# First attention's weighted values: the later key tile kept in single fp32 buffers and multiplied in one fp32 matmul, with the hi/lo split kept only for the earlier key tile

A Trainium2 kernel in raw Bass, reviewed for correctness before it was run.

## The reference

~~~python
import numpy as np
import jax
import jax.numpy as jnp
def _softmax(x, axis=-1):
    return jax.nn.softmax(x, axis=axis)
def _gelu(x):
    return jax.nn.gelu(x, approximate=True)
def _silu(x):
    return jax.nn.silu(x)
def _sigmoid(x):
    return jax.nn.sigmoid(x)
def _layernorm(x, axis=-1, eps=1e-05):
    m = jnp.mean(x, axis=axis, keepdims=True)
    v = jnp.var(x, axis=axis, keepdims=True)
    return (x - m) / jnp.sqrt(v + eps)
def _scatter_add(tgt, idx, src, axis=0):
    return tgt.at[idx].add(src)
def _segment_sum(src, seg, n):
    return jax.ops.segment_sum(src, seg, n)
kernel_name = 'mk_macaron_d2_jaxref_r8_cb1164'
def setup_inputs(seed: int=0):
    np.random.seed(seed)
    _w = jnp.asarray
    def _L0_attn_setup():
        import jax, jax.numpy as jnp
        import numpy as np
        B, S, D = (2, 128, 512)
        H, KVH, HD = (32, 8, 128)
        GROUPS = H // KVH
        LAT, LH = (128, 32)
        THETA = 10000.0
        SCALE = 1.0 / float(np.sqrt(HD))
        def _rope_cos_sin(seq_len, head_dim, theta):
            inv_freq = 1.0 / theta ** (jnp.arange(0, head_dim, 2, dtype=jnp.float32) / head_dim)
            t = jnp.arange(seq_len, dtype=jnp.float32)
            freqs = jnp.outer(t, inv_freq)
            emb = jnp.concatenate([freqs, freqs], axis=-1)
            return (jnp.cos(emb), jnp.sin(emb))
        def _rotate_half(x):
            h = x.shape[-1] // 2
            return jnp.concatenate([-x[..., h:], x[..., :h]], axis=-1)
        def _apply_rope(x, cos, sin):
            return x * cos[None, None] + _rotate_half(x) * sin[None, None]
        def _causal_attn(q, k, v, scale):
            s = jnp.einsum('bhqd,bhkd->bhqk', q, k) * scale
            mask = jnp.tril(jnp.ones((q.shape[2], k.shape[2]), dtype=bool))
            s = jnp.where(mask[None, None], s, jnp.finfo(s.dtype).min)
            p = jax.nn.softmax(s, axis=-1)
            return jnp.einsum('bhqk,bhkd->bhqd', p, v)
        key = jax.random.key(seed)
        ks = jax.random.split(key, 9)
        sd = 0.02
        mk = lambda k, shape: jax.random.normal(k, shape, dtype=jnp.float32) * sd
        return {'hidden_states': jax.random.normal(ks[0], (B, S, D), dtype=jnp.float32), 'w_q': mk(ks[1], (D, H * HD)), 'w_k': mk(ks[2], (D, KVH * HD)), 'w_v': mk(ks[3], (D, KVH * HD)), 'w_o': mk(ks[4], (H * HD, D)), 'w_lq': mk(ks[5], (D, LAT)), 'w_lk': mk(ks[6], (LAT, LH * HD)), 'w_lv': mk(ks[7], (D, LH * HD)), 'w_lo': mk(ks[8], (LH * HD, D))}
    _L0_attn_in = _L0_attn_setup()
    def _L0_ffn_setup():
        import jax, jax.numpy as jnp
        import numpy as np
        M = 512
        K = 512
        def _make_2to4_mask(key, shape):
            scores = jax.random.normal(key, shape)
            g = scores.reshape(shape[0], shape[1] // 4, 4)
            rank = jnp.argsort(jnp.argsort(-jnp.abs(g), axis=-1), axis=-1)
            return (rank < 2).reshape(shape).astype(jnp.float32)
        key = jax.random.key(seed)
        k_x, k_w12, k_b12, k_w3, k_b3, k_m = jax.random.split(key, 6)
        x = jax.random.normal(k_x, (4, 256, K), dtype=jnp.float32)
        w12_dense = jax.random.normal(k_w12, (2 * M, K), dtype=jnp.float32) * (1.0 / np.sqrt(K))
        mask12 = _make_2to4_mask(k_m, (2 * M, K))
        w12 = w12_dense * mask12
        b12 = jax.random.normal(k_b12, (2 * M,), dtype=jnp.float32) * 0.01
        w3 = jax.random.normal(k_w3, (M, M), dtype=jnp.float32) * (1.0 / np.sqrt(M))
        b3 = jax.random.normal(k_b3, (M,), dtype=jnp.float32) * 0.01
        return {'x': x, 'w12': w12, 'b12': b12, 'w3': w3, 'b3': b3}
    _L0_ffn_in = _L0_ffn_setup()
    def _L1_attn_setup():
        import jax, jax.numpy as jnp
        import numpy as np
        B, S, E, H = (2, 256, 512, 32)
        D = E // H
        ROPE_BASE = 10000.0
        MASK_VAL = -66504.0
        def _rope(x, cos, sin):
            x1, x2 = jnp.split(x, 2, axis=-1)
            return jnp.concatenate([x1 * cos - x2 * sin, x2 * cos + x1 * sin], axis=-1)
        key = jax.random.key(seed)
        k1, k2, k3, k4, k5 = jax.random.split(key, 5)
        return {'hidden_states': jax.random.normal(k1, (B, S, E), dtype=jnp.float32), 'qkv_w': jax.random.normal(k2, (E, 3 * E), dtype=jnp.float32) * 0.02, 'qkv_b': jax.random.normal(k3, (3 * E,), dtype=jnp.float32) * 0.02, 'out_w': jax.random.normal(k4, (E, E), dtype=jnp.float32) * 0.02, 'out_b': jax.random.normal(k5, (E,), dtype=jnp.float32) * 0.02}
    _L1_attn_in = _L1_attn_setup()
    def _L1_ffn_setup():
        import jax, jax.numpy as jnp
        import numpy as np
        HIDDEN = 512
        INTER = 1376
        RANK = 128
        B, S = (2, 256)
        key = jax.random.key(seed)
        ks = jax.random.split(key, 7)
        sc = 0.02
        return {'x': jax.random.normal(ks[0], (B, S, HIDDEN), dtype=jnp.float32), 'U1': jax.random.normal(ks[1], (HIDDEN, RANK), dtype=jnp.float32) * sc, 'V1': jax.random.normal(ks[2], (RANK, 2 * INTER), dtype=jnp.float32) * sc, 'U2': jax.random.normal(ks[3], (INTER, RANK), dtype=jnp.float32) * sc, 'V2': jax.random.normal(ks[4], (RANK, HIDDEN), dtype=jnp.float32) * sc, 'b1': jax.random.normal(ks[5], (2 * INTER,), dtype=jnp.float32) * sc, 'b2': jax.random.normal(ks[6], (HIDDEN,), dtype=jnp.float32) * sc}
    _L1_ffn_in = _L1_ffn_setup()
    _d = {'L0_attn_hidden_states': _L0_attn_in['hidden_states'], 'L0_attn_w_q': _L0_attn_in['w_q'], 'L0_attn_w_k': _L0_attn_in['w_k'], 'L0_attn_w_v': _L0_attn_in['w_v'], 'L0_attn_w_o': _L0_attn_in['w_o'], 'L0_attn_w_lq': _L0_attn_in['w_lq'], 'L0_attn_w_lk': _L0_attn_in['w_lk'], 'L0_attn_w_lv': _L0_attn_in['w_lv'], 'L0_attn_w_lo': _L0_attn_in['w_lo'], 'L0_ffn_w12': _L0_ffn_in['w12'], 'L0_ffn_b12': _L0_ffn_in['b12'], 'L0_ffn_w3': _L0_ffn_in['w3'], 'L0_ffn_b3': _L0_ffn_in['b3'], 'L1_attn_qkv_w': _L1_attn_in['qkv_w'], 'L1_attn_qkv_b': _L1_attn_in['qkv_b'], 'L1_attn_out_w': _L1_attn_in['out_w'], 'L1_attn_out_b': _L1_attn_in['out_b'], 'L1_ffn_U1': _L1_ffn_in['U1'], 'L1_ffn_V1': _L1_ffn_in['V1'], 'L1_ffn_U2': _L1_ffn_in['U2'], 'L1_ffn_V2': _L1_ffn_in['V2'], 'L1_ffn_b1': _L1_ffn_in['b1'], 'L1_ffn_b2': _L1_ffn_in['b2']}
    _x0 = _d['L0_attn_hidden_states']
    _d['L0_attn_hidden_states'] = jax.random.normal(jax.random.fold_in(jax.random.key(seed), 1), (4, 256, 512), dtype=_x0.dtype)
    del _x0
    return _d
def reference(L0_attn_hidden_states, L0_attn_w_q, L0_attn_w_k, L0_attn_w_v, L0_attn_w_o, L0_attn_w_lq, L0_attn_w_lk, L0_attn_w_lv, L0_attn_w_lo, L0_ffn_w12, L0_ffn_b12, L0_ffn_w3, L0_ffn_b3, L1_attn_qkv_w, L1_attn_qkv_b, L1_attn_out_w, L1_attn_out_b, L1_ffn_U1, L1_ffn_V1, L1_ffn_U2, L1_ffn_V2, L1_ffn_b1, L1_ffn_b2):
    def _L0_attn_ref(hidden_states, w_q, w_k, w_v, w_o, w_lq, w_lk, w_lv, w_lo):
        import jax, jax.numpy as jnp
        import numpy as np
        B, S, D = (2, 128, 512)
        H, KVH, HD = (32, 8, 128)
        GROUPS = H // KVH
        LAT, LH = (128, 32)
        THETA = 10000.0
        SCALE = 1.0 / float(np.sqrt(HD))
        def _rope_cos_sin(seq_len, head_dim, theta):
            inv_freq = 1.0 / theta ** (jnp.arange(0, head_dim, 2, dtype=jnp.float32) / head_dim)
            t = jnp.arange(seq_len, dtype=jnp.float32)
            freqs = jnp.outer(t, inv_freq)
            emb = jnp.concatenate([freqs, freqs], axis=-1)
            return (jnp.cos(emb), jnp.sin(emb))
        def _rotate_half(x):
            h = x.shape[-1] // 2
            return jnp.concatenate([-x[..., h:], x[..., :h]], axis=-1)
        def _apply_rope(x, cos, sin):
            return x * cos[None, None] + _rotate_half(x) * sin[None, None]
        def _causal_attn(q, k, v, scale):
            s = jnp.einsum('bhqd,bhkd->bhqk', q, k) * scale
            mask = jnp.tril(jnp.ones((q.shape[2], k.shape[2]), dtype=bool))
            s = jnp.where(mask[None, None], s, jnp.finfo(s.dtype).min)
            p = jax.nn.softmax(s, axis=-1)
            return jnp.einsum('bhqk,bhkd->bhqd', p, v)
        x = hidden_states
        bsz, q_len, _ = x.shape
        q = (x @ w_q).reshape(bsz, q_len, H, HD).transpose(0, 2, 1, 3)
        k = (x @ w_k).reshape(bsz, q_len, KVH, HD).transpose(0, 2, 1, 3)
        v = (x @ w_v).reshape(bsz, q_len, KVH, HD).transpose(0, 2, 1, 3)
        lq = x @ w_lq
        lk = (lq @ w_lk).reshape(bsz, q_len, LH, HD).transpose(0, 2, 1, 3)
        lv = (x @ w_lv).reshape(bsz, q_len, LH, HD).transpose(0, 2, 1, 3)
        cos, sin = _rope_cos_sin(q_len, HD, THETA)
        q = _apply_rope(q, cos, sin)
        k = _apply_rope(k, cos, sin)
        lk = _apply_rope(lk, cos, sin)
        k = jnp.repeat(k, GROUPS, axis=1)
        v = jnp.repeat(v, GROUPS, axis=1)
        attn = _causal_attn(q, k, v, SCALE)
        lat = _causal_attn(q, lk, lv, SCALE)
        attn = attn.transpose(0, 2, 1, 3).reshape(bsz, q_len, H * HD)
        lat = lat.transpose(0, 2, 1, 3).reshape(bsz, q_len, LH * HD)
        return attn @ w_o + lat @ w_lo
    def _L0_ffn_ref(x, w12, b12, w3, b3):
        import jax, jax.numpy as jnp
        import numpy as np
        M = 512
        K = 512
        def _make_2to4_mask(key, shape):
            scores = jax.random.normal(key, shape)
            g = scores.reshape(shape[0], shape[1] // 4, 4)
            rank = jnp.argsort(jnp.argsort(-jnp.abs(g), axis=-1), axis=-1)
            return (rank < 2).reshape(shape).astype(jnp.float32)
        x12 = jnp.einsum('bsk,mk->bsm', x, w12) + b12
        x1, x2 = jnp.split(x12, 2, axis=-1)
        x4 = jax.nn.silu(x1) * x2
        return jnp.einsum('bsm,nm->bsn', x4, w3) + b3
    def _L1_attn_ref(hidden_states, qkv_w, qkv_b, out_w, out_b):
        import jax, jax.numpy as jnp
        import numpy as np
        B, S, E, H = (2, 256, 512, 32)
        D = E // H
        ROPE_BASE = 10000.0
        MASK_VAL = -66504.0
        def _rope(x, cos, sin):
            x1, x2 = jnp.split(x, 2, axis=-1)
            return jnp.concatenate([x1 * cos - x2 * sin, x2 * cos + x1 * sin], axis=-1)
        b, s, e = hidden_states.shape
        qkv = hidden_states @ qkv_w + qkv_b
        q, k, v = jnp.split(qkv, 3, axis=-1)
        q = q.reshape(b, s, H, D)
        k = k.reshape(b, s, H, D)
        v = v.reshape(b, s, H, D)
        half = D // 2
        inv_freq = 1.0 / ROPE_BASE ** (jnp.arange(0, half, dtype=jnp.float32) / half)
        ang = jnp.arange(s, dtype=jnp.float32)[:, None] * inv_freq[None, :]
        cos = jnp.cos(ang)[None, :, None, :]
        sin = jnp.sin(ang)[None, :, None, :]
        q = _rope(q, cos, sin)
        k = _rope(k, cos, sin)
        scale = 1.0 / jnp.sqrt(jnp.asarray(D, dtype=hidden_states.dtype))
        scores = jnp.einsum('bqhd,bkhd->bhqk', q, k) * scale
        causal = jnp.tril(jnp.ones((s, s), dtype=scores.dtype))
        scores = scores + (1.0 - causal) * MASK_VAL
        probs = jax.nn.softmax(scores, axis=-1)
        ctx = jnp.einsum('bhqk,bkhd->bqhd', probs, v).reshape(b, s, e)
        return ctx @ out_w + out_b
    def _L1_ffn_ref(x, U1, V1, U2, V2, b1, b2):
        import jax, jax.numpy as jnp
        import numpy as np
        HIDDEN = 512
        INTER = 1376
        RANK = 128
        B, S = (2, 256)
        P = jnp.einsum('bsh,hr->bsr', x, U1)
        H = jnp.einsum('bsr,rf->bsf', P, V1) + b1
        gate, up = (H[..., :INTER], H[..., INTER:])
        act = jax.nn.silu(gate) * up
        Z = jnp.einsum('bsi,ir->bsr', act, U2)
        out = jnp.einsum('bsr,rh->bsh', Z, V2) + b2
        return out
    x = L0_attn_hidden_states
    x = x + 0.5 * _L0_ffn_ref(_layernorm(x, axis=-1), L0_ffn_w12, L0_ffn_b12, L0_ffn_w3, L0_ffn_b3)
    x = x + _L0_attn_ref(_layernorm(x, axis=-1), L0_attn_w_q, L0_attn_w_k, L0_attn_w_v, L0_attn_w_o, L0_attn_w_lq, L0_attn_w_lk, L0_attn_w_lv, L0_attn_w_lo)
    x = x + 0.5 * _L0_ffn_ref(_layernorm(x, axis=-1), L0_ffn_w12, L0_ffn_b12, L0_ffn_w3, L0_ffn_b3)
    x = x + 0.5 * _L1_ffn_ref(_layernorm(x, axis=-1), L1_ffn_U1, L1_ffn_V1, L1_ffn_U2, L1_ffn_V2, L1_ffn_b1, L1_ffn_b2)
    x = x + _L1_attn_ref(_layernorm(x, axis=-1), L1_attn_qkv_w, L1_attn_qkv_b, L1_attn_out_w, L1_attn_out_b)
    x = x + 0.5 * _L1_ffn_ref(_layernorm(x, axis=-1), L1_ffn_U1, L1_ffn_V1, L1_ffn_U2, L1_ffn_V2, L1_ffn_b1, L1_ffn_b2)
    return x
_drawn_inputs = setup_inputs
def setup_inputs(seed=0):
    import zlib
    import numpy as np
    out = dict(_drawn_inputs(seed))
    spreads = {}
    factors = {'L0_attn_w_q': 3.59,
     'L0_attn_w_k': 3.68,
     'L0_attn_w_lq': 8.0,
     'L0_attn_w_lk': 8.0,
     'L0_ffn_b12': 8.0,
     'L0_ffn_b3': 5.642,
     'L1_attn_qkv_b': 54.528,
     'L1_attn_out_b': 200.0,
     'L1_ffn_U1': 8.0,
     'L1_ffn_V1': 8.0,
     'L1_ffn_U2': 8.0,
     'L1_ffn_V2': 8.0,
     'L1_ffn_b1': 8.0,
     'L1_ffn_b2': 190.4,
     'L1_attn_qkv_w': 8.0,
     'L1_attn_out_w': 8.0}
    for name, (base, spread) in spreads.items():
        noise = np.random.default_rng([zlib.crc32(name.encode()), seed]).standard_normal(out[name].shape)
        drawn = base * np.exp(spread * noise) if base else spread * noise
        out[name] = jnp.asarray(drawn.astype(out[name].dtype))
    for name, factor in factors.items():
        out[name] = (out[name] * factor).astype(out[name].dtype)
    return out
~~~

## The kernel before

This version passed the check below.

Parts that the change does not touch are left out, as marked.

~~~python
from contextlib import ExitStack
import numpy as np
import concourse.bass as bass
from concourse import mybir
F32 = mybir.dt.float32
F32R = mybir.dt.float32r
ALU = mybir.AluOpType
ACT = mybir.ActivationFunctionType
P = 128
BATCH, SEQ, DIM = 4, 256, 512
TOKENS = BATCH * SEQ
TILES = TOKENS // P
KC = DIM // P
CH = 512
HI, LO = 0, 1
PASSES = ((HI, HI), (HI, LO), (LO, HI))
EPS = 1e-5
HEADS0, KVH, HD = 32, 8, 128
GH = HEADS0 // KVH
G_CHUNKS = 19
C_K, C_Q, C_LK, C_LVV, C_WO, C_WLO = 0, 1, 5, 6, 11, 15
SPLIT_AT = {2: [17, 14], 3: [18], 11: [1], 12: [0, 2], 13: [3, 6], 14: [4, 7], 15: [8, 9],
            16: [10, 11, 15, 12], 17: [16, 13]}
SPLIT_LATE = {13: [5]}
SPLIT_FROM = 11
TURN = [c for s in sorted(SPLIT_AT) for c in SPLIT_AT[s] + SPLIT_LATE.get(s, [])]
OWN = sum(len(c) for s, c in SPLIT_AT.items() if s < SPLIT_FROM)
BEFORE = TURN[OWN:]
WEIGHTS_FOR = {2 + h: [C_WO + h, C_WLO + h] for h in range(GH)}
WEIGHTS_FOR.update({14: [C_K, C_Q, C_LK], 15: [C_Q + 1], 16: [C_Q + 2], 17: [C_Q + 3]})
LVW = GH * HD + HD
HALF = LVW // 2
M0 = 4
INTER = 1376
# ... lines 35 to 38 left out
FIRST = [0, 4, 1, 5, 8, 2, 6, 9, 3, 7, 10, 11]
OWN_AHEAD = 5
BESIDE = [(0, 3)] * 7 + [(0, 0), (3, 0)]
# ... lines 42 to 44 left out
LAST = [0, 3, 6, 9, 1, 4, 7, 10, 2, 5, 8]
W_F0A = 0
W_LQ = W_F0A + F0_CHUNKS
# ... lines 48 to 51 left out
W_ALL = W_A1 + A1_CHUNKS
TAIL = TURN[:OWN] + [c for c in TURN[OWN:] if c < F0_CHUNKS]
T_ID = 0
T_MH = T_ID + P
T_HEAD = T_MH + 2
T_FIRST = T_HEAD + 2
T_M0 = T_FIRST
T_M1 = T_M0 + 3 * P
T_COS = T_M1 + 3 * P
T_SIN = T_COS + 2 * SEQ
T_R1 = T_SIN + 2 * SEQ
T_ALL = T_R1 + 4 * 2 * D1
B_12 = 0
B_1 = B_12 + 2 * M0
B_ALL = B_1 + 2 * M1
RAW = 4
def constants():
# ... lines 69 to 82 left out
    t[:, T_SIN + SEQ:T_SIN + 2 * SEQ] = sin
    half = D1 // 2
    inv = (1.0 / np.float32(10000.0) ** (np.arange(0, half, dtype=np.float32) / np.float32(half))).astype(np.float32)
    ang = (np.arange(SEQ, dtype=np.float32)[:, None] * inv[None, :]).astype(np.float32)
    c1 = np.concatenate([np.cos(ang), np.cos(ang)], 1).reshape(2, P, D1).transpose(1, 0, 2)
# ... lines 88 to 92 left out
def program(nc, x_in, w_in, table_in, bias_in, rows_in, out):
    ctx = ExitStack()
    with ctx:
        def sem(name):
            return ctx.enter_context(nc.semaphore(name))
        def sb(scope, name, shape, dt=F32):
            return scope.enter_context(nc.sbuf_tensor(name, shape, dt))
        x = sb(ctx, "x", [P, TILES, DIM])
        table = sb(ctx, "table", [P, T_ALL])
        biases = sb(ctx, "biases", [P, B_ALL])
        row = sb(ctx, "row", [P, DIM])
        raw = sb(ctx, "raw", [P, RAW, CH])
        work = sb(ctx, "work", [P, 4, CH])
        stats = sb(ctx, "stats", [P, 2, 6])
        mean_var = sb(ctx, "mean_var", [P, 2, 2])
        var_eps = sb(ctx, "var_eps", [P, 2])
        rstd = sb(ctx, "rstd", [P, 2])
        neg_max = sb(ctx, "neg_max", [P, 4, 2])
        row_sum = sb(ctx, "row_sum", [P, 4, 2])
        inv_sum = sb(ctx, "inv_sum", [P, 4, 2])
        W = [sb(ctx, f"W{i}", [P, G_CHUNKS * CH], F32R) for i in (HI, LO)]
        xnA = [sb(ctx, f"xnA{i}", [P, KC, CH], F32R) for i in (HI, LO)]
        pz = [W[i][:, A1_CHUNKS * CH:(A1_CHUNKS + 2) * CH].rearrange("p (s n) -> p s n", s=2)
              for i in (HI, LO)]
        with ExitStack() as a:
            xnB = [sb(a, f"xnB{i}", [P, KC, CH], F32R) for i in (HI, LO)]
            with ExitStack() as s:
                WF0 = [sb(s, f"WF0_{i}", [P, F0_CHUNKS * CH], F32R) for i in (HI, LO)]
                h0 = [sb(s, f"h0_{i}", [P, 2, CH], F32R) for i in (HI, LO)]
            with ExitStack() as s:
                qk = [sb(s, f"qk{i}", [P, 6, SEQ], F32R) for i in (HI, LO)]
                lvv = [sb(s, f"lvv{i}", [P, 2, LVW], F32R) for i in (HI, LO)]
                pt0 = [sb(s, f"pt0_{i}", [P, 2, 3 * P], F32R) for i in (HI, LO)]
                lqT = [sb(s, f"lqT{i}", [P, TOKENS], F32R) for i in (HI, LO)]
                s0 = sb(s, "s0", [P, 4, 3 * P])
                with ExitStack() as entry:
                    normed = sb(entry, "normed", [P, 4, DIM])
                oT0 = [sb(s, f"oT0_{i}", [P, 4, SEQ], F32R) for i in (HI, LO)]
            with ExitStack() as s:
                WF1 = [sb(s, f"WF1_{i}", [P, F1_CHUNKS * CH], F32R) for i in (HI, LO)]
                h1 = [sb(s, f"h1_{i}", [P, 2, CH], F32R) for i in (HI, LO)]
                b_qk = sb(s, "b_qk", [P, 2 * DIM])
        with ExitStack() as a:
            kT = sb(a, "kT", [P, 2, SEQ])
            qz = sb(a, "qz", [P, 2, 2, SEQ])
            vz = sb(a, "vz", [P, 2, 2, 2, P])
            pt1 = sb(a, "pt1", [P, 4, 3 * P])
            oT1 = [sb(a, f"oT1_{i}", [P, 6, SEQ], F32R) for i in (HI, LO)]
            qk1 = sb(a, "qkB", [P, 2, 2, 2 * DIM])
            v1 = sb(a, "v1", [P, 2, DIM])
            s1 = sb(a, "s1", [P, 8, 3 * P])
            b_neg_max = sb(a, "b_neg_max", [P, 8, 2])
            b_row_sum = sb(a, "b_row_sum", [P, 8, 2])
            b_inv_sum = sb(a, "b_inv_sum", [P, 8, 4])
            b_val = sb(a, "b_val", [P, DIM])
        bank = [ctx.enter_context(nc.psum_tensor(f"bank{i}", [P, CH], F32)) for i in range(8)]
        ident = table[:, T_ID:T_ID + P]
        x_loaded = [sem(f"x_loaded{t}") for t in range(TILES)]
        table_loaded = sem("table_loaded")
        table_rest = sem("table_rest")
        row_loaded = sem("row_loaded")
        b_qk_loaded = sem("b_qk_loaded")
        b_val_loaded = sem("b_val_loaded")
# ... lines 156 to 161 left out
        class Stream:
# ... lines 163 to 191 left out
            def split_hi(self, act, j, dst, g=None):
                s, before, per, _ = self.at[j]
                turn = 0 if g is None else g
                act.wait_ge(raw_loaded[s], 16 * (before + 1) + turn * (16 * per))
                nc.scalar.copy(dst[HI], raw[:, s, :]).then_inc(w_hi, 1)
            def split_lo(self, dve, j, dst, g=None):
                s = self.at[j][0]
                turn = 0 if g is None else g
                dve.wait_ge(w_hi, self.base + j + 1 + turn * self.n)
                nc.vector.tensor_tensor(dst[LO], raw[:, s, :], dst[HI].bitcast(F32),
                                        ALU.subtract).then_inc(w_split, 1)
            def split_lo_pool(self, pool, j, dst):
                pool.wait_ge(w_hi, self.base + j + 1)
                pool.wait_ge(w_split, self.base + j)
                nc.gpsimd.tensor_tensor(dst[LO], raw[:, self.at[j][0], :], dst[HI].bitcast(F32),
                                        ALU.subtract).then_inc(w_split, 1)
            def ready(self, eng, j, g=None):
                turn = 0 if g is None else g
                eng.wait_ge(w_split, self.base + j + 1 + turn * self.n)
        def chunk(w, c):
            return [w[i][:, c * CH:(c + 1) * CH] for i in (HI, LO)]
        st_f0a = Stream(F0_CHUNKS)
        st_lq = Stream(1)
# ... lines 215 to 238 left out
        def ln_apply(dve, n, slot, xt, to=None):
# ... lines 240 to 242 left out
            nc.vector.tensor_scalar(work[:, slot, :] if to is None else to, xt, mean_var[:, slot, 0:1],
                                    rstd[:, slot:slot + 1], ALU.subtract, ALU.mult).then_inc(ln_xn, 1)
        def ln_power(pool, n, slot):
            pool.wait_ge(ln_var, n + 1)
            nc.gpsimd.tensor_tensor(rstd[:, slot:slot + 1], var_eps[:, slot:slot + 1],
                                    table[:, T_MH:T_MH + 1], ALU.pow).then_inc(ln_rstd, 1)
        def ln_turn(pe, n, slot, b, buffer=work, banks=1):
            pe.wait_ge(ln_xn, n + 1)
            at_least(pe, ln_done, n + 1 - banks)
            for c in range(KC):
                last = nc.tensor.transpose(bank[b][:, c * P:(c + 1) * P],
                                           buffer[:, slot, c * P:(c + 1) * P], ident)
            last.then_inc(ln_turned, 1)
        def turned(b):
            return bank[b][:, :].rearrange("p (c n) -> p c n", c=KC)
        def ln_hi_part(act, n, b, dst):
            act.wait_ge(ln_turned, n + 1)
            nc.scalar.copy(dst[HI], turned(b)).then_inc(ln_hi, 1)
        def ln_lo_part(dve, n, b, dst):
            dve.wait_ge(ln_hi, n + 1)
            nc.vector.tensor_tensor(dst[LO], turned(b), dst[HI].bitcast(F32),
                                    ALU.subtract).then_inc(ln_done, 1)
        def xn(i, c, tokens):
            half, at = (xnA, xnB)[tokens.start // CH], tokens.start // CH * CH
            return half[i][:, c, tokens.start - at:tokens.stop - at]
        def xn_tile(t):
            half, at = (xnA, xnB)[t * P // CH], t * P % CH
            return [half[i][:, :, at:at + P] for i in (HI, LO)]
        def product(out_ap, lhs, rhs, start=True, stop=True):
            for k, (i, j) in enumerate(PASSES):
                last = nc.tensor.matmul(out_ap, lhs(i), rhs(j), start=start and k == 0,
                                        stop=stop and k == 2)
            return last
# ... lines 276 to 285 left out
        RING, LNB, ZB = (0, 1, 2), 3, 4
        class FFN:
# ... lines 288 to 338 left out
            def ln_tiles(self, k, m):
# ... lines 340 to 342 left out
                return [(self.ln0 + 4 + t, 4 + t)] if k == 0 else [(self.ln_next + t, t)]
            def turns(self, i, mid=False):
                k, m = self.at(i)
                if k == 0:
# ... lines 347 to 371 left out
            def tensor(self, pe):
                M = self.M
# ... lines 374 to 474 left out
            def scalar(self, act):
                M = self.M
# ... lines 477 to 508 left out
            def low_rank_hi(self, act, z, slot, b):
                act.wait_ge(pz_ready, z + 1)
                nc.scalar.copy(pz[HI][:, slot, :], bank[b][:, :]).then_inc(pz_hi, 1)
            def vector(self, dve):
                M = self.M
# ... lines 514 to 540 left out
                for i in range(2 * M + 1):
                    (k, m), q = self.at(i), self.m0 + i
                    if i > 0:
                        slot = (q - 1) % 2
                        dve.wait_ge(f_hi, q)
                        nc.vector.tensor_tensor(self.h[LO][:, slot, :], work[:, 2 + slot, :],
                                                self.h[HI][:, slot, :].bitcast(F32),
                                                ALU.subtract).then_inc(f_lo, 1)
                    for z in self.low_rank(i):
                        self.low_rank_lo(dve, *z)
# ... lines 551 to 580 left out
            def low_rank_lo(self, dve, z, slot, b):
                dve.wait_ge(pz_hi, z + 1)
                nc.vector.tensor_tensor(pz[LO][:, slot, :], bank[b][:, :], pz[HI][:, slot, :].bitcast(F32),
                                        ALU.subtract).then_inc(pz_lo, 1)
            def gpsimd(self, pool):
                if self.first:
# ... lines 587 to 605 left out
        ffn0a = FFN(0, WF0, h0, 0, 4, 0, 0, True, lot(st_f0a, WF0, FIRST),
                    lot(st_lq, W, [C_WO + 3]) + lot(st_a0, W, BEFORE))
        ffn0b = FFN(0, W, h0, 16, 4, X2, 1, False, (), lot(st_f1a, WF1, range(F1_CHUNKS)),
                    (st_tail, len(TAIL) - 1))
        ffn1a = FFN(1, WF1, h1, 24, 2, X3, 2, False, (), lot(st_a1, W, range(A1_CHUNKS)),
                    (st_f1a, F1_CHUNKS - 1))
        ffn1b = FFN(1, W, h1, 40, 0, X5, 4, False, (), (), (st_f1b, F1_CHUNKS - 1))
        a_proj = sem("a_proj")
        a_proj_free = sem("a_proj_free")
        a_swapped = sem("a_swapped")
        a_sin = sem("a_sin")
# ... lines 617 to 623 left out
        a_norm = sem("a_norm")
        a_turned = sem("a_turned")
        a_pt_hi = sem("a_pt_hi")
        a_pt = sem("a_pt")
        a_val_hi = sem("a_val_hi")
        a_pv = sem("a_pv")
        a_o_hi = sem("a_o_hi")
        a_o_lo = sem("a_o_lo")
# ... lines 632 to 636 left out
        PT, OB, OUTB = 4, 5, (6, 7)
        LQB = (1, OUTB[1])
        STEPS0 = BATCH * GH
        FILLS, ROPES = 9, 5
        AHEAD = 3
        class Step:
            def __init__(self, g, s):
                self.g, self.s = g, s
                self.batch, self.h = divmod(s, GH)
                self.first = isinstance(g, int) and g == 0 and s < 1
                self.second = isinstance(g, int) and g == 0 and s < 2
# ... lines 648 to 650 left out
                self.key = self.queries and self.h == GH - 2
                self.tokens = slice(self.batch % BATCH * SEQ, (self.batch % BATCH + 1) * SEQ)
                self.added = 1 + 2 * self.batch + g * (2 * BATCH)
            def near(self, d):
                return Step(self.g, self.s + d)
# ... lines 656 to 659 left out
            def fill(self, what):
                i = 6 if what == "k" else (0, 5, 7, 8)[self.h] if what == "q" else 1 + what
                n = FILLS * self.batch + i + AHEAD
                return self.g * (BATCH * FILLS) + n, n % 2
            def rope(self, what):
                i = 2 if what == "k" else (0, 1, 3, 4)[self.h]
                n = ROPES * self.batch + i + AHEAD
                return self.g * (BATCH * ROPES) + n, n % 2
            def columns(self, what):
                return slice(SEQ, 2 * SEQ) if what == "k" else slice(0, 2 * SEQ)
            def target(self, what):
                if what == "k":
                    at = 4 + self.near(2).batch % 2
                    return [qk[i][:, at, :] for i in (HI, LO)]
                at = 2 * (self.h % 2)
                return [qk[i][:, at:at + 2, :].rearrange("p a n -> p (a n)") for i in (HI, LO)]
        def a0_run(eng, step, other_half):
            step(Step(0, 0))
# ... lines 678 to 698 left out
        def a0_latent(pe, i):
# ... lines 700 to 703 left out
            for c in range(KC):
                at = (C_WO + 3) * CH + c * P
                last = product(bank[LQB[i]][:, :], lambda p: W[p][:, at:at + P],
                               lambda p: xn(p, c, slice(i * CH, (i + 1) * CH)), c == 0, c == KC - 1)
            last.then_inc(a_lq, 1)
# ... lines 709 to 725 left out
        def a0_claim(pe, st, what):
            n, s = st.fill(what)
            pe.wait_ge(a_proj_free, n + 1)
            return bank[s]
        def a0_keys(pe, st):
            dst, to = a0_claim(pe, st, "k"), st.near(2)
            for c in range(KC):
                w = C_K * CH + c * P
                last = product(dst[:, SEQ:2 * SEQ], lambda p: W[p][:, w:w + P],
                               lambda p: xn(p, c, to.tokens), c == 0, c == KC - 1)
            last.then_inc(a_proj, 1)
        def a0_queries(pe, st, part=None):
            to = st.near(2)
# ... lines 739 to 741 left out
            for c in range(KC) if part is None else range(2 * part, 2 * part + 2):
                w = (C_Q + to.h) * CH + c * P
                product(dst[:, 0:SEQ], lambda p: W[p][:, w:w + P],
                        lambda p: xn(p, c, to.tokens), c == 0, c == KC - 1)
            if part == 0:
                return
            w = C_LK * CH + to.h * P
            product(dst[:, SEQ:2 * SEQ], lambda p: W[p][:, w:w + P],
                    lambda p: lqT[p][:, to.tokens]).then_inc(a_proj, 1)
        def a0_values(pe, st):
            for i in range(4):
                tt, half = divmod(i, 2)
                dst = a0_claim(pe, st, i)
                t = st.tokens.start + tt * P
                for c in range(KC):
                    w = C_LVV * CH + c * LVW + half * HALF
                    last = product(dst[:, 0:HALF], lambda p: xn(p, c, slice(t, t + P)),
                                   lambda p: W[p][:, w:w + HALF], c == 0, c == KC - 1)
                last.then_inc(a_proj, 1)
        def score_columns(k, qt):
            n = (qt + 1) * P
            return bank[2 + qt][:, (1 - k) * n:(2 - k) * n]
        def a0_tensor_step(pe, st):
            def scores():
                pe.wait_ge(a_rope_lo, st.near(-2).rope("q")[0] + 3)
                pe.wait_ge(a_min, st.inst(1)[0] + 1)
                q, k = 2 * (st.h % 2), 4 + st.batch % 2
                pair = slice(q + 1, k + 1, k - q - 1)
                for qt in range(2):
                    n = (qt + 1) * P
                    dst = bank[2 + qt][:, 0:2 * n].rearrange("p (a n) -> p a n", a=2)
                    last = product(dst, lambda p: qk[p][:, q, qt * P:(qt + 1) * P],
                                   lambda p: qk[p][:, pair, 0:n])
                last.then_inc(a_scores, 1)
            def turn(k):
                n, s = st.near(-1).inst(k)
                pe.wait_ge(a_norm, n + 1)
                pe.wait_ge(a_pt, n + 1)
                for blk in range(3):
                    last = nc.tensor.transpose(bank[PT][:, blk * P:(blk + 1) * P],
                                               s0[:, s, blk * P:(blk + 1) * P], ident)
                last.then_inc(a_turned, 1)
            def weigh(k):
                before = st.near(-1)
                n, _ = before.inst(k)
                col = before.h * P if k else GH * P
                if before.h == 0 and k == 0:
                    pe.wait_ge(a_proj_free, before.fill(3)[0] + 3)
                pe.wait_ge(a_pt, n + 2)
                pe.wait_ge(a_o_lo, n + 1)
                product(bank[OB][:, 0:SEQ], lambda p: lvv[p][:, 0, col:col + P],
                        lambda p: pt0[p][:, k, 0:2 * P], True, False)
                product(bank[OB][:, P:SEQ], lambda p: lvv[p][:, 1, col:col + P],
                        lambda p: pt0[p][:, k, 2 * P:3 * P], False, True).then_inc(a_pv, 1)
            def output(k):
                done = st.near(-2)
                n, s = done.inst(k)
                first, end = done.h == 0 and k == 0, done.h == GH - 1 and k == 1
                if first:
                    pe.wait_ge(a_added, done.added)
                pe.wait_ge(a_o_lo, n + 2)
                w = ((C_WLO if k else C_WO) + done.h) * CH
                for tt in range(2):
                    last = product(bank[OUTB[tt]][:, :], lambda p: oT0[p][:, s, tt * P:(tt + 1) * P],
                                   lambda p: W[p][:, w:w + CH], first, end)
                    if end:
                        last.then_inc(a_out, 1)
            lag1, lag2 = lagging(st), not st.second
            if st.first:
                a0_queries(pe, st)
            if lag1:
                turn(0)
            if st.heads:
                scores()
            if st.s in WEIGHTS_FOR:
                weights(pe, st, WEIGHTS_FOR[st.s])
            if st.key:
                a0_keys(pe, st)
            if st.queries and not st.first:
                a0_queries(pe, st, 0)
            if lag1:
                weigh(0)
                turn(1)
            if st.queries and not st.first:
# ... lines 826 to 838 left out
            for t in next_norms(st):
                if t == 0:
                    pe.wait_ge(a_proj_free, st.near(-1).fill("q")[0] + 3)
                ln_turn(pe, 16 + t, t % 2, t % 2, banks=2)
        def next_norms(st):
# ... lines 844 to 847 left out
        def a0_scalar(act):
            def latent_hi(i):
                act.wait_ge(a_lq, i + 1)
                nc.scalar.copy(lqT[HI][:, i * CH:(i + 1) * CH], bank[LQB[i]][:, :]).then_inc(a_lq_hi, 1)
            def tiles_hi(tiles):
                for t in tiles:
# ... lines 854 to 860 left out
            a0_rope_hi(act, Step(0, -2), "k")
            a0_rope_hi(act, Step(0, -2), "q")
            a0_swap(act, Step(0, -1), "q")
            a0_swap(act, Step(0, 0), "q")
            tiles_hi((4, 5))
            a0_run(act, lambda st: a0_scalar_step(act, st), other_half)
        def a0_swap(act, st, what):
            n, s = st.rope(what)
            f, fs = st.fill(what)
            cols, half = st.columns(what), P // 2
            act.wait_ge(a_proj, f + 1)
            act.wait_ge(a_rope_lo, n + 1)
            nc.scalar.copy(work[0:half, s, cols], bank[fs][half:P, cols])
            nc.scalar.copy(work[half:P, s, cols], bank[fs][0:half, cols]).then_inc(a_swapped, 1)
        def a0_rope_hi(act, st, what):
            n, s = st.rope(what)
            act.wait_ge(a_rope, n + 1)
            nc.scalar.copy(st.target(what)[HI], work[:, 2 + s, st.columns(what)]).then_inc(a_rope_hi, 1)
        def a0_scalar_step(act, st):
            before = st.near(-1)
            def exponentials(k):
                n, s = st.inst(k)
                act.wait_ge(a_min, n + 3)
                for qt, cols in ((0, slice(0, P)), (1, slice(P, 3 * P))):
                    last = nc.scalar.activation(s0[:, s, cols], s0[:, s, cols], ACT.Exp,
                                                bias=neg_max[:, s, qt:qt + 1], scale=-1.0,
                                                accum_out=row_sum[:, s, qt:qt + 1])
                last.then_inc(a_exp, 1)
            def turned_out(k):
                act.wait_ge(a_turned, before.inst(k)[0] + 1)
                nc.scalar.copy(pt0[HI][:, k, :], bank[PT][:, 0:3 * P]).then_inc(a_pt_hi, 1)
            def values_hi(i):
                tt, half = divmod(i, 2)
                f, fs = st.fill(i)
                act.wait_ge(a_proj, f + 1)
                nc.scalar.copy(lvv[HI][:, tt, half * HALF:(half + 1) * HALF],
                               bank[fs][:, 0:HALF]).then_inc(a_val_hi, 1)
            def result_hi(k):
                n, s = before.inst(k)
                act.wait_ge(a_pv, n + 1)
                nc.scalar.copy(oT0[HI][:, s, :], bank[OB][:, 0:SEQ]).then_inc(a_o_hi, 1)
            turn_of = None if st.last_group else st.g
            if lagging(st):
                turned_out(0)
            if before.queries:
                a0_rope_hi(act, before, "q")
            if st.heads:
                exponentials(0)
            if st.key:
                a0_swap(act, st, "k")
            if st.first:
                values_hi(0)
            if st.heads:
                exponentials(1)
            if lagging(st):
                result_hi(0)
                turned_out(1)
            for stream, j, dst in step_splits(st, False):
                stream.split_hi(act, j, dst, turn_of)
            if st.key:
                a0_rope_hi(act, st, "k")
            if st.queries and not st.first:
                a0_swap(act, st, "q")
            if lagging(st):
                result_hi(1)
            if st.h == 0 and st.heads:
                for i in range(1 if st.first else 0, 4):
                    values_hi(i)
            for stream, j, dst in step_splits(st, True):
                stream.split_hi(act, j, dst, turn_of)
            for t in next_norms(st):
                ln_hi_part(act, 16 + t, t % 2, xn_tile(t))
        def a0_vector(dve):
            for s, n in ((a_proj_free, 2), (a_rope_lo, 2), (a_min, 2), (a_pt, 1), (a_o_lo, 1),
                         (a_added, 1)):
                dve.sem_inc(s, n)
            def latent_lo(i):
                dve.wait_ge(a_lq_hi, i + 1)
                cols = slice(i * CH, (i + 1) * CH)
                nc.vector.tensor_tensor(lqT[LO][:, cols], bank[LQB[i]][:, :], lqT[HI][:, cols].bitcast(F32),
                                        ALU.subtract).then_inc(a_lq_lo, 1)
            def moments(tiles):
                for t in tiles:
                    ln_moments(dve, 8 + t, t % 2, x[:, t, :])
            def apply(tiles):
                for t in tiles:
                    ln_apply(dve, 8 + t, t % 2, x[:, t, :], normed[:, t - 4, :])
            def tiles_lo(tiles):
                for t in tiles:
                    ln_lo_part(dve, 8 + t, OUTB[t % 2], xn_tile(t))
            def other_half():
                tiles_lo((4, 5))
                apply((6, 7))
                tiles_lo((6, 7))
                latent_lo(1)
            latent_lo(0)
            dve.wait_ge(x_written, X1)
# ... lines 958 to 969 left out
        def a0_cosine(dve, st, what):
            n, s = st.rope(what)
            _, fs = st.fill(what)
            cols = st.columns(what)
            dve.wait_ge(a_swapped, n + 1)
            dve.wait_ge(a_rope_lo, n + 1)
            nc.vector.tensor_tensor(work[:, 2 + s, cols], bank[fs][:, cols],
                                    table[:, T_COS + cols.start:T_COS + cols.stop],
                                    ALU.mult).then_inc(a_proj_free, 1)
        def a0_rotate(dve, st, what):
            n, s = st.rope(what)
            cols = st.columns(what)
            dve.wait_ge(a_sin, n + 1)
            dve.wait_ge(a_proj_free, st.fill(what)[0] + 3)
            nc.vector.tensor_tensor(work[:, 2 + s, cols], work[:, 2 + s, cols], work[:, s, cols],
                                    ALU.add).then_inc(a_rope, 1)
        def a0_vector_step(dve, st):
            before = st.near(-1)
            def minima(k):
                _, s = st.inst(k)
                if k == 0:
                    dve.wait_ge(a_scores, st.number() + 1)
                    dve.sem_inc(passed, 1)
                nc.vector.tensor_tensor_reduce(s0[:, s, 0:P], score_columns(k, 0), table[:, T_M0:T_M0 + P],
                                               1.0, 3e38, ALU.add, ALU.min, neg_max[:, s, 0:1])
                nc.vector.tensor_tensor_reduce(s0[:, s, P:3 * P], score_columns(k, 1),
                                               table[:, T_M0 + P:T_M0 + 3 * P],
                                               1.0, 3e38, ALU.add, ALU.min,
                                               neg_max[:, s, 1:2]).then_inc(a_min, 1)
            def inverses(k):
                n, s = st.inst(k)
                dve.wait_ge(a_exp, n + 1)
                nc.vector.reciprocal(inv_sum[:, s, :], row_sum[:, s, :]).then_inc(a_inv, 1)
            def result_lo(k):
                n, s = before.inst(k)
                dve.wait_ge(a_o_hi, n + 1)
                nc.vector.tensor_tensor(oT0[LO][:, s, :], bank[OB][:, 0:SEQ], oT0[HI][:, s, :].bitcast(F32),
                                        ALU.subtract).then_inc(a_o_lo, 1)
            def turned_lo(k):
                n, _ = before.inst(k)
                dve.wait_ge(a_pt_hi, n + 1)
                nc.vector.tensor_tensor(pt0[LO][:, k, :], bank[PT][:, 0:3 * P],
                                        pt0[HI][:, k, :].bitcast(F32), ALU.subtract).then_inc(a_pt, 1)
            def values(i):
                tt, half = divmod(i, 2)
                f, fs = st.fill(i)
                cols = slice(half * HALF, (half + 1) * HALF)
                dve.wait_ge(a_val_hi, st.g * (4 * BATCH) + (4 * st.batch + i + 1))
                nc.vector.tensor_tensor(lvv[LO][:, tt, cols], bank[fs][:, 0:HALF],
                                        lvv[HI][:, tt, cols].bitcast(F32),
                                        ALU.subtract).then_inc(a_proj_free, 1)
            turn_of = None if st.last_group else st.g
            if before.queries:
                a0_rotate(dve, before, "q")
            if lagging(st):
                turned_lo(0)
            if st.heads:
                minima(0)
                minima(1)
            if st.key:
                a0_cosine(dve, st, "k")
            if st.first:
                a0_cosine(dve, st, "q")
            if st.heads:
                inverses(0)
            if st.first:
                values(0)
            if st.heads:
                inverses(1)
            for t in next_norms(st):
                dve.wait_ge(a_added, 1 + (KVH - 1) * TILES + t + 1)
                ln_moments(dve, 16 + t, t % 2, x[:, t, :])
            if st.key:
                a0_rotate(dve, st, "k")
            if lagging(st):
                result_lo(0)
                turned_lo(1)
            for stream, j, dst in step_splits(st, False):
                stream.split_lo(dve, j, dst, turn_of)
            if st.queries and not st.first:
                a0_cosine(dve, st, "q")
            if lagging(st):
                result_lo(1)
            if st.h == 1 and not st.second:
                done = st.near(-2)
                for tt in range(2):
                    xt = x[:, 2 * (done.batch % BATCH) + tt, :]
                    dve.wait_ge(a_out, done.added + tt)
                    nc.vector.tensor_tensor(xt, xt, bank[OUTB[tt]][:, :], ALU.add).then_inc(a_added, 1)
            if st.h == 0 and st.heads:
                for i in range(1 if st.first else 0, 4):
                    values(i)
            for stream, j, dst in step_splits(st, True):
                stream.split_lo(dve, j, dst, turn_of)
            for t in next_norms(st):
# ... lines 1065 to 1081 left out
        def a0_sine(pool, st, what):
            n, s = st.rope(what)
            cols = st.columns(what)
            pool.wait_ge(a_swapped, n + 1)
            nc.gpsimd.tensor_tensor(work[:, s, cols], work[:, s, cols],
                                    table[:, T_SIN + cols.start:T_SIN + cols.stop],
                                    ALU.mult).then_inc(a_sin, 1)
        def a0_rope_lo(pool, st, what):
# ... lines 1090 to 1092 left out
            nc.gpsimd.tensor_tensor(lo, work[:, 2 + s, st.columns(what)], hi.bitcast(F32),
                                    ALU.subtract).then_inc(a_rope_lo, 1)
        def a0_gpsimd_step(pool, st):
            if st.near(-1).queries:
# ... lines 1097 to 1137 left out
        LAST_AT = [20, 20, 21, 22, 23, 24, 25, 26, 27, 28, 29]
        SCORE, PTB, OUT1, FILL = (0, 1, 2, 3), (4, 5), 6, 7
        PER_BATCH = 2 * GR1
        QUADS = BATCH * PER_BATCH
        STEPS1 = QUADS + 1
        SLOTS = 8
        ORING = 6
        PROJ = [(0, 0), (1, 0), (0, 1), (1, 1), (2, 0), (2, 1)]
        PROJ_STEP = {1: 0, 2: 1, 3: 2, 4: 3, 7: 4}
        def fill_of(n):
            b, s = divmod(n, PER_BATCH)
            if n >= QUADS:
                return None
            if s == 0 and b > 0:
                return ("proj", b, 5)
            if s in PROJ_STEP and b + 1 < BATCH:
                return ("proj", b + 1, PROJ_STEP[s])
            if s in (5, 6) and b > 0:
                return ("out", b - 1, s - 5)
            return None
        def norm_of(n):
            b, s = divmod(n, PER_BATCH)
            if n >= QUADS:
                return None
            if b + 1 == BATCH:
                return (b, s) if s < 4 else None
            if s == PER_BATCH - 1 and b + 2 < BATCH:
                return b + 1, 0
            return (b, 1) if s == 0 else None
        def prep_of(n):
            group = n // 2 + 1
            return divmod(group, GR1) if n % 2 == 0 and n + 2 < QUADS else None
        FILL_USES = [("norm", 0, 0)]
        for n in range(QUADS):
            FILL_USES += [fill_of(n)] if fill_of(n) else []
            FILL_USES += [("norm", *norm_of(n))] if norm_of(n) else []
        FILL_USES += [("out", BATCH - 1, 0)]
        def norm_no(b, tt):
            return LN1 + 2 + 2 * b + tt
# ... lines 1177 to 1314 left out
        def b_pt_copy(eng, m, j):
            eng.wait_ge(b_turned, 4 * m + j + 1)
            copy = nc.vector.tensor_copy if j == 3 else nc.scalar.copy
            copy(pt1[:, j, :], bank[PTB[j % 2]][:, 0:3 * P]).then_inc(b_pt[j % 2], 1)
        def b_scalar_step(act, n):
            def exponentials(j):
# ... lines 1321 to 1340 left out
            if before and n % 2 == 0:
                group = n // 2 - 1
                act.wait_ge(b_pv, group + 1)
                nc.scalar.copy(oT1[HI][:, group % ORING, :], bank[OUT1][:, 0:SEQ]).then_inc(b_o_hi, 1)
            if here:
                b_pt_copy(act, n, 0)
# ... lines 1347 to 1429 left out
        def b_vector_step(dve, n):
# ... lines 1431 to 1476 left out
            if before and n % 2 == 0:
                group = n // 2 - 1
                dve.wait_ge(b_o_hi, group + 1)
                nc.vector.tensor_tensor(oT1[LO][:, group % ORING, :], bank[OUT1][:, 0:SEQ],
                                        oT1[HI][:, group % ORING, :].bitcast(F32),
                                        ALU.subtract).then_inc(b_o_lo, 1)
            if roped:
                b_vector_turned(dve, *roped)
# ... lines 1485 to 1513 left out
        VALUES_AT = {1: 0, 2: 1, 4: 2, 6: 3}
# ... lines 1515 to 1686 left out
def kernel(**inputs):
# ... lines 1688 to 1695 left out
    args = [nc.dram_tensor(f"in_{n}", v.shape, F32, kind="ExternalInput").ap() for n, v in arrays.items()]
    args.append(nc.dram_tensor("out", (TOKENS, DIM), F32, kind="ExternalOutput").ap())
# ... lines 1698 to 1701 left out
~~~

## The change

The weighted-value product of the first attention has two parts: keys 0–127 against all 256 queries, and keys 128–255 against the last 128 queries. The change keeps the three-pass hi/lo float32r product for the first part. It stores the later keys' values and turned probabilities once, as plain fp32 in `lvv_late` and `pt0_late`, and multiplies them with a single fp32 matmul. ScalarE loses two value copies per batch and a third of each probability copy. VectorE copies the late parts straight out of PSUM, and 3.5 KiB of SBUF per partition is freed.

~~~diff
--- before.py
+++ after.py
@@ -120,10 +120,12 @@
                 WF0 = [sb(s, f"WF0_{i}", [P, F0_CHUNKS * CH], F32R) for i in (HI, LO)]
                 h0 = [sb(s, f"h0_{i}", [P, 2, CH], F32R) for i in (HI, LO)]
             with ExitStack() as s:
                 qk = [sb(s, f"qk{i}", [P, 6, SEQ], F32R) for i in (HI, LO)]
-                lvv = [sb(s, f"lvv{i}", [P, 2, LVW], F32R) for i in (HI, LO)]
-                pt0 = [sb(s, f"pt0_{i}", [P, 2, 3 * P], F32R) for i in (HI, LO)]
+                lvv = [sb(s, f"lvv{i}", [P, LVW], F32R) for i in (HI, LO)]
+                lvv_late = sb(s, "lvv_late", [P, LVW])
+                pt0 = [sb(s, f"pt0_{i}", [P, 2, 2 * P], F32R) for i in (HI, LO)]
+                pt0_late = sb(s, "pt0_late", [P, 2, P])
                 lqT = [sb(s, f"lqT{i}", [P, TOKENS], F32R) for i in (HI, LO)]
                 s0 = sb(s, "s0", [P, 4, 3 * P])
                 with ExitStack() as entry:
                     normed = sb(entry, "normed", [P, 4, DIM])
@@ -788,12 +790,12 @@
                 if before.h == 0 and k == 0:
                     pe.wait_ge(a_proj_free, before.fill(3)[0] + 3)
                 pe.wait_ge(a_pt, n + 2)
                 pe.wait_ge(a_o_lo, n + 1)
-                product(bank[OB][:, 0:SEQ], lambda p: lvv[p][:, 0, col:col + P],
-                        lambda p: pt0[p][:, k, 0:2 * P], True, False)
-                product(bank[OB][:, P:SEQ], lambda p: lvv[p][:, 1, col:col + P],
-                        lambda p: pt0[p][:, k, 2 * P:3 * P], False, True).then_inc(a_pv, 1)
+                product(bank[OB][:, 0:SEQ], lambda p: lvv[p][:, col:col + P],
+                        lambda p: pt0[p][:, k, :], True, False)
+                nc.tensor.matmul(bank[OB][:, P:SEQ], lvv_late[:, col:col + P], pt0_late[:, k, :],
+                                 start=False, stop=True).then_inc(a_pv, 1)
             def output(k):
                 done = st.near(-2)
                 n, s = done.inst(k)
                 first, end = done.h == 0 and k == 0, done.h == GH - 1 and k == 1
@@ -887,14 +889,13 @@
                                                 accum_out=row_sum[:, s, qt:qt + 1])
                 last.then_inc(a_exp, 1)
             def turned_out(k):
                 act.wait_ge(a_turned, before.inst(k)[0] + 1)
-                nc.scalar.copy(pt0[HI][:, k, :], bank[PT][:, 0:3 * P]).then_inc(a_pt_hi, 1)
+                nc.scalar.copy(pt0[HI][:, k, :], bank[PT][:, 0:2 * P]).then_inc(a_pt_hi, 1)
             def values_hi(i):
-                tt, half = divmod(i, 2)
                 f, fs = st.fill(i)
                 act.wait_ge(a_proj, f + 1)
-                nc.scalar.copy(lvv[HI][:, tt, half * HALF:(half + 1) * HALF],
+                nc.scalar.copy(lvv[HI][:, i * HALF:(i + 1) * HALF],
                                bank[fs][:, 0:HALF]).then_inc(a_val_hi, 1)
             def result_hi(k):
                 n, s = before.inst(k)
                 act.wait_ge(a_pv, n + 1)
@@ -923,9 +924,9 @@
                 a0_swap(act, st, "q")
             if lagging(st):
                 result_hi(1)
             if st.h == 0 and st.heads:
-                for i in range(1 if st.first else 0, 4):
+                for i in range(1 if st.first else 0, 2):
                     values_hi(i)
             for stream, j, dst in step_splits(st, True):
                 stream.split_hi(act, j, dst, turn_of)
             for t in next_norms(st):
@@ -1006,19 +1007,25 @@
                 nc.vector.tensor_tensor(oT0[LO][:, s, :], bank[OB][:, 0:SEQ], oT0[HI][:, s, :].bitcast(F32),
                                         ALU.subtract).then_inc(a_o_lo, 1)
             def turned_lo(k):
                 n, _ = before.inst(k)
+                dve.wait_ge(a_turned, n + 1)
+                nc.vector.tensor_copy(pt0_late[:, k, :], bank[PT][:, 2 * P:3 * P])
                 dve.wait_ge(a_pt_hi, n + 1)
-                nc.vector.tensor_tensor(pt0[LO][:, k, :], bank[PT][:, 0:3 * P],
+                nc.vector.tensor_tensor(pt0[LO][:, k, :], bank[PT][:, 0:2 * P],
                                         pt0[HI][:, k, :].bitcast(F32), ALU.subtract).then_inc(a_pt, 1)
             def values(i):
                 tt, half = divmod(i, 2)
                 f, fs = st.fill(i)
                 cols = slice(half * HALF, (half + 1) * HALF)
-                dve.wait_ge(a_val_hi, st.g * (4 * BATCH) + (4 * st.batch + i + 1))
-                nc.vector.tensor_tensor(lvv[LO][:, tt, cols], bank[fs][:, 0:HALF],
-                                        lvv[HI][:, tt, cols].bitcast(F32),
-                                        ALU.subtract).then_inc(a_proj_free, 1)
+                if tt == 0:
+                    dve.wait_ge(a_val_hi, st.g * (2 * BATCH) + (2 * st.batch + i + 1))
+                    nc.vector.tensor_tensor(lvv[LO][:, cols], bank[fs][:, 0:HALF],
+                                            lvv[HI][:, cols].bitcast(F32),
+                                            ALU.subtract).then_inc(a_proj_free, 1)
+                else:
+                    dve.wait_ge(a_proj, f + 1)
+                    nc.vector.tensor_copy(lvv_late[:, cols], bank[fs][:, 0:HALF]).then_inc(a_proj_free, 1)
             turn_of = None if st.last_group else st.g
             if before.queries:
                 a0_rotate(dve, before, "q")
             if lagging(st):
~~~

## The check

The check is the build for the chip, then a run in the instruction-level simulator with its race detector on. The run must end, and the outputs must be finite and agree with the reference within bounds. The ways it can end:

A. it passes
B. a data race: two accesses to the same memory (SBUF, PSUM or DRAM) that nothing orders, a PSUM bank conflict among them
C. a semaphore race: a wait that different increments can meet, or an increment or clear that is not ordered with a wait and can change what the wait sees
D. deadlock or hang: instructions wait on each other for ever, whether the build finds the cycle, the simulator stops, or the run times out
E. NaN or inf turns up in an output or on the way
F. wrong values: finite, but they differ from the reference by more than the check allows
G. a read of memory that was never written or still holds another tile's data, or an access out of bounds
H. the build refuses the kernel: no space, an operand or instruction that the hardware rules do not allow, or a check of the builder such as low-precision accumulation
I. the chip stops the program with an error

## The review, before the run

**Shapes and numerics: safe.** `lvv_late[:, col:col + P]` and `pt0_late[:, k, :]` are both [128,128] fp32, and the output `bank[OB][:, P:SEQ]` is 128 columns wide. Block 2 of the turned tile is keys 128–255 against queries 128–255, so the pairing is right. The first product starts the group over all 256 columns, and the late matmul adds with `start=False`. One fp32 product should lose nothing against the three passes.

**Value counts: safe.** `values_hi` now runs for i = 0 and 1, or early 0 and then 1 when `st.first`. That is two increments of `a_val_hi` per batch and 8 per group. The wait `st.g * (2 * BATCH) + (2 * st.batch + i + 1)` matches. All four `values(i)` still raise `a_proj_free` in the old order, so `a0_claim` and the `before.fill(3)[0] + 3` wait in `weigh` keep their meaning.

**`lvv_late`: safe.** VectorE waits for `a_proj` at `f + 1` and is then the only reader of that fill bank, so its increment alone may free it. Overwriting follows `result_lo(1)`, which waits for `a_o_hi`. ScalarE raises that only after `a_pv` of the previous batch's last product.

**`pt0_late` as SBUF: safe.** The copy waits for `a_turned` at `n + 1`. In PE order `turn(k)` follows the previous step's `weigh(k)`, so the old contents have been read. The next VectorE instruction raises `a_pt`, which covers the copy for PE. This code already relies on a later increment covering an earlier instruction, as in `a0_swap` and `minima`.

**Moved buffers: probably safe.** `lvv` plus `lvv_late` takes 7680 bytes against 10240, and the `pt0` pair 5120 against 6144. Assuming stack allocation, `lqT`, `s0`, `normed` and `oT0` move down by 3584 bytes.
- `lqT` stays inside the low half of `WF0`. Its writes follow `a_lq`, and so follow the first FFN's gate and up matmuls.
- `normed` is written after `x_written` reaches `X1`.
- `oT0` now lies at 39424–47616. It meets low chunks 8–10 of `WF1` rather than only chunk 10. Those are split late in the second FFN, after waits on PE work that follows the attention.
- `oT0` no longer meets `h0`.

**Bank `PT`: the least trusted place.** After `turn(k)`, PE raises `a_turned` once and two engines are released by that same value.
- ScalarE: `act.wait_ge(a_turned, before.inst(k)[0] + 1)`, then a copy from `bank[PT][:, 0:2 * P]`.
- VectorE: `dve.wait_ge(a_turned, n + 1)`, then `tensor_copy(pt0_late[:, k, :], bank[PT][:, 2 * P:3 * P])`.

Both read bank 4 on all 128 partitions. The wait on `a_pt_hi`, which used to put every VectorE read of this bank after ScalarE's, now stands after the new copy. Nothing else orders the two reads, in either direction. `a_pt` holds back only the next PE write.

Disjoint columns do not help. The Trainium skill's page "PSUM — Partial Sum Buffer" says that two engines on one bank and quadrant at once collide, ScalarE reads against VectorE reads included, even on different columns.

Elsewhere in the visible code such pairs are chained: `a0_cosine` waits for `a_swapped`, `ln_lo_part` for `ln_hi`, `result_lo` for `a_o_hi`. The new pair occurs twice in every lagging step. Moving the copy below the `a_pt_hi` wait would order it.

The remaining doubt is whether the detector reports a conflict between two reads. If it looks only for pairs with a write, nothing else found here stops the kernel.

Chances: A 0.25, B 0.64, C 0.01, D 0.02, E 0.01, F 0.02, G 0.02, H 0.02, I 0.01.

Forecast: B.

## The result

The version failed with a data race.

~~~text
PsumBankConflict: PSUM bank conflict (core 0): Activation READ(bank4) and the earlier DVE READ(bank4) both use PSUM bank 4, partitions 0-31, and nothing orders them: the earlier instruction is DVE instruction #137 and engine Activation is only synchronized with DVE instructions through #135. Two engines may not access one 2048-byte PSUM bank within the same 32-partition quadrant at the same time, reads included and whether or not their bytes overlap (here partitions 0-127 on DVE and 0-127 on Activation): the bank is one single-ported RAM per partition and the hardware does not arbitrate. On trn2 the NEFF runs to completion and NRT reports TRAINIUM_NC_ERROR_TYPE_PSUM_COLLISION (NRT_EXEC_COMPLETED_WITH_ERR, code 1004), a colliding read can return corrupted data and a colliding Activation or DVE write is mostly dropped; measured for every pairing of a PE write, an Activation read or write and a DVE read or write in one block, clean across quadrants and across banks. Order the two with a semaphore wait, or put them on different banks. (neuron-cc's scheduler fences such pairs, in a pass concourse does not run; Tile serializes the accesses to each PSUM bank.)
Prior Instruction I-9184 : DVE TensorCopy wait:S[a_turned]>=1 out=[dt.float32@pt0_late_set:[[256, 128], [1, 128]]] in=[dt.float32@bank4_set+256:[[512, 128], [1, 128]]] 
Current Instruction I-6765 : ACT TensorCopy wait:S[a_turned]>=1 out=[dt.float32r@pt0_0_set:[[512, 128], [1, 256]]] in=[dt.float32@bank4_set:[[512, 128], [1, 256]]]  update:S[a_pt_hi]++1
~~~

## The repair

A later version passed the same check. Against the failing version:

~~~diff
--- before.py
+++ after.py
@@ -1002,21 +1002,20 @@
                 dve.wait_ge(a_exp, n + 1)
                 nc.vector.reciprocal(inv_sum[:, s, :], row_sum[:, s, :]).then_inc(a_inv, 1)
             def result_lo(k):
                 n, s = before.inst(k)
                 dve.wait_ge(a_o_hi, n + 1)
                 nc.vector.tensor_tensor(oT0[LO][:, s, :], bank[OB][:, 0:SEQ], oT0[HI][:, s, :].bitcast(F32),
                                         ALU.subtract).then_inc(a_o_lo, 1)
             def turned_lo(k):
                 n, _ = before.inst(k)
-                dve.wait_ge(a_turned, n + 1)
+                dve.wait_ge(a_pt_hi, n + 1)
                 nc.vector.tensor_copy(pt0_late[:, k, :], bank[PT][:, 2 * P:3 * P])
-                dve.wait_ge(a_pt_hi, n + 1)
                 nc.vector.tensor_tensor(pt0[LO][:, k, :], bank[PT][:, 0:2 * P],
                                         pt0[HI][:, k, :].bitcast(F32), ALU.subtract).then_inc(a_pt, 1)
             def values(i):
                 tt, half = divmod(i, 2)
                 f, fs = st.fill(i)
                 cols = slice(half * HALF, (half + 1) * HALF)
                 if tt == 0:
                     dve.wait_ge(a_val_hi, st.g * (2 * BATCH) + (2 * st.batch + i + 1))
                     nc.vector.tensor_tensor(lvv[LO][:, cols], bank[fs][:, 0:HALF],
~~~

## Why

**The fault.** After the change, one increment of `a_turned` releases two engines onto the same PSUM bank. In `turn(k)` PE transposes three blocks into `bank[PT]`, where `PT` is 4, and raises `a_turned` once. Two reads then wait for the same value:

- ScalarE, in `turned_out`: `act.wait_ge(a_turned, before.inst(k)[0] + 1)`, then `nc.scalar.copy(pt0[HI][:, k, :], bank[PT][:, 0:2 * P])`.
- VectorE, in `turned_lo`: `dve.wait_ge(a_turned, n + 1)`, then `nc.vector.tensor_copy(pt0_late[:, k, :], bank[PT][:, 2 * P:3 * P])`.

Neither waits for the other. The wait `dve.wait_ge(a_pt_hi, n + 1)` stands below the new copy, so it orders only the subtraction after it. `a_pt` is raised by that subtraction and holds back PE's next transpose; it does nothing for ScalarE's current read.

In the version before, `turned_lo` read this bank only in the subtraction, after `a_pt_hi`. That chain was PE, then ScalarE, then VectorE, then PE. The change added a VectorE read one link too early.

**The message.** Both printed instructions carry `wait:S[a_turned]>=1`, so `n` is 0: this is the first turn of all. The VectorE copy reads `bank4_set+256`, which is column 256, or `2 * P`, and writes `pt0_late` at offset 0, so `k` is 0. The ScalarE copy reads columns 0 to 255 of the same bank and raises `a_pt_hi`. The VectorE copy is DVE instruction #137, and ScalarE is ordered only after DVE instructions through #135, so nothing places one read before the other. The columns are disjoint, but the rule counts the bank and the partitions, not the bytes.

**The repair.** It removes `dve.wait_ge(a_turned, n + 1)` and moves `dve.wait_ge(a_pt_hi, n + 1)` above the copy. ScalarE raises `a_pt_hi` when its copy completes, so both VectorE reads now follow ScalarE's read.

The dropped wait is not missed, because ScalarE itself waited for `a_turned` before the copy that raises `a_pt_hi`. The other direction also holds. PE's next `turn` waits for `a_pt`, which the subtraction raises after the late copy on the same engine, and ScalarE's next read in `turned_out` waits for that turn.

This is a cure. The two accesses are separated by a real completion wait, and nothing was hidden from the checker. The price is that the two copies can no longer overlap.

**What had no part in it.** The repair leaves everything else alone: the `lvv_late` buffer, the halved `a_val_hi` counts, the `a_proj` wait in `values`, the single fp32 matmul in `weigh` and the moved SBUF buffers. The repaired version passed with all of them, so none of them fails this check.

**Not settled.** The runs do not show which VectorE instruction #135 is. They also do not show whether the failing version's values would have been right, because the conflict is all that the printed result reports.

## On a chip

Yes, it can do harm on a chip. The skill page "PSUM — Partial Sum Buffer" reports that overlapping ScalarE and VectorE reads of one bank and quadrant raised the collision error on every execute measured, even on disjoint columns, and that colliding reads mostly got wrong data. One semaphore value releases both reads here, so they can overlap, but this kernel's run on a chip is not shown.

## The review in hindsight

The review was right and named the exact pair. The deciding step was to list the readers of `bank[PT]` and ask what orders them: "After `turn(k)`, PE raises `a_turned` once and two engines are released by that same value." It then noticed that the `a_pt_hi` wait "now stands after the new copy", and it did not accept disjoint columns as a defence. The remedy it offered, putting the copy below the `a_pt_hi` wait, gives the order that the repair uses.

It left 0.25 on a pass because it doubted "whether the detector reports a conflict between two reads." The printed message settles that: "reads included and whether or not their bytes overlap".

Its other findings agree with the repaired run, which kept those lines and passed. Its addresses for the moved buffers rested on an assumed stack allocation, and no run shows those addresses.

## What to carry to other kernels

When a change gives a second engine its own read of a PSUM bank, list every reader and writer of that bank by bank and 32-partition quadrant, and find the wait that separates each pair from different engines. Two waits on the producer's semaphore order each reader after the producer but leave the readers unordered with each other. Disjoint columns are no protection, and neither is the fact that both accesses are reads. If an existing wait already chains the engines, check whether the new access can go behind it, and check what then holds back the next access to the bank.
